# A change to a kernel

A Trainium2 kernel in raw Bass for eight cores. Each change is traced through the code before it is run; then its result is given, and at the end why.

## The inputs

The reference program's inputs, by name, type and shape, before any split over the cores:

~~~text
x: float32 [16, 56, 56, 384]
L0_conv_w_h: float32 [384, 384]
L0_conv_b_h: float32 [384]
L0_conv_w_c: float32 [384, 384]
L0_conv_b_c: float32 [384]
L0_conv_w_r1: float32 [384, 96]
L0_conv_b_r1: float32 [96]
L0_conv_w_r2: float32 [96, 1152]
L0_conv_b_r2: float32 [1152]
L0_conv_w_p: float32 [384, 384]
L0_conv_b_p: float32 [384]
~~~

## The kernel

This version passes the check below. Parts that the changes do not touch are left out, as marked.

~~~python
import numpy as np
import concourse.bass as bass
from concourse import mybir
from contextlib import ExitStack
WINDOW_W, WINDOW_C = 5, 20
LOW, HIGH = WINDOW_C // 2, WINDOW_C - WINDOW_C // 2 - 1
SHIFT_PERIOD = 8
SHIFTS = (-2, -1, 0, 1, 2, 1, 0, -1)
MOVED = tuple(r for r in range(SHIFT_PERIOD) if SHIFTS[r])
STILL = tuple(r for r in range(SHIFT_PERIOD) if not SHIFTS[r])
GROUPS = 32
EPS = 1e-5
TINY = 2.0 ** -63
P = 128
CORES = 8
ERF_TOP = (-2.72614225801306e-10, 2.77068142495902e-08, -2.10102402082508e-06, -5.69250639462346e-05,
           -7.34990630326855e-04, -2.95459980854025e-03, -1.60960333262415e-02)
ERF_LOW = (0.0, 0.0, -1.45660718464996e-05, -2.13374055278905e-04, -1.68282697438203e-03,
           -7.37332916720468e-03, -1.42647390514189e-02)
def geometry(shape):
    B, H, W, C = shape
    g = dict(B=B, H=H, W=W, C=C, KT=C // P, NPX=H * W, ROWS=8)
    g["PITCH"] = W + 2
    g["CHUNKS"] = H // g["ROWS"]
    g["CPX"] = g["ROWS"] * W
    return g
def edge_rows(C):
    KT, rows, at = C // P, [], 0
    for k in range(KT - 1):
        rows.append((k, P - LOW, LOW, at))
        at += LOW
    for k in range(1, KT):
        rows.append((k, 0, HIGH, at))
        at += HIGH
    return rows, at
def channel_slabs(C):
    KT, each = C // P, P // SHIFT_PERIOD
    def block(t, r):
        return [t * P + q * SHIFT_PERIOD + r for q in range(each)]
    last = [block(KT - 1, r) for r in MOVED]
    more = SHIFT_PERIOD - len(MOVED)
    slabs = [sum([block(t, r) for r in MOVED] + last[more * t:more * (t + 1)], []) for t in range(KT - 1)]
    rest = sum(last[more * (KT - 1):], [])
    return slabs, rest, [c for c in range(C) if c % SHIFT_PERIOD in STILL]
def constant_blob(g):
    C, KT, W, H = g["C"], g["KT"], g["W"], g["H"]
    blobs, at = ([], []), {}
    def put(name, a, blob=0):
        full = np.zeros((P, a.shape[1]), np.float32)
        full[:a.shape[0]] = a
        n = sum(b.shape[1] for b in blobs[blob])
        blobs[blob].append(full)
        at[name] = (n, n + a.shape[1])
# ... lines 54 to 61 left out
    for m, members in enumerate(slabs + [3 * rest]):
        for k in range(KT):
            near = same[k * P:(k + 1) * P][:, members]
            if near.any():
                put(f"slab{k}{m}", np.pad(near, ((0, 0), (0, P - len(members)))), 1)
    box = ((c[:, None] >= c[None, :] - LOW) & (c[:, None] <= c[None, :] + HIGH)).astype(np.float64)
    rows, _ = edge_rows(C)
    for m in range(KT):
        edge = np.zeros((P, P))
        for k, first, count, row in rows:
            if abs(k - m) == 1:
                part = box[k * P + first:k * P + first + count, m * P:(m + 1) * P]
                edge[row:row + count] = part
# ... lines 75 to 92 left out
    def __init__(self, eng, sem, per_image, image):
        self.eng, self.sem, self.per, self.base, self.k = eng, sem, per_image, per_image * image, 0
    def __call__(self, ins):
        self.k += 1
        ins.then_inc(self.sem, 1)
    def settle(self):
        self.eng.wait_ge(self.sem, self.base + self.k)
    def then(self, ins):
        self(ins)
        self.settle()
    def end(self):
        assert self.k == self.per, (self.k, self.per)
def build(nc, g, at, xP, whT, whsT, wcT, w_p, w_r1, w_r2, vecs, blob, ones, outP):
    f32, f16, bf16 = mybir.dt.float32, mybir.dt.float16, mybir.dt.bfloat16
    ALU, ACT, AX = mybir.AluOpType, mybir.ActivationFunctionType, mybir.AxisListType
    B, H, W, C, KT, NPX = (g[k] for k in ("B", "H", "W", "C", "KT", "NPX"))
    ROWS, CHUNKS, CPX, PITCH = (g[k] for k in ("ROWS", "CHUNKS", "CPX", "PITCH"))
    assert B == 2
    CQ = w_r1.shape[1]
    BANK = 512
    HALO = 2 * W
    SLAB = ROWS * PITCH
    LEAD = WINDOW_W
    ROW = LEAD + SLAB
    WS = 64.0
    GM = KT * CHUNKS
    NF = 2 * KT
    SLOT = (0, 1, 2, 0, 1, 2, 1)
    SLOTS = 3
    USES = [SLOT.count(s) for s in range(SLOTS)]
    slabs, rest, still = channel_slabs(C)
    FULL, REST = len(slabs), len(rest)
    REST_K = 3 * REST
    NH = FULL * P + REST_K
    EACH = P // SHIFT_PERIOD
    STILL_AT, STILL_STEP = STILL[0], STILL[1] - STILL[0]
    XG0, XG1, XH, XA = 14, 15, 12, 10
    READS = ((0, 1, 2, 3, 4, 5, 6), (6, 5, 4, 0, 1, 2, 3))
    STAGED = (4, 5, 6)
    EDGES, EDGE_N = edge_rows(C)
    LOWROW = P // 2
    EDGE_K = LOWROW + EDGE_N
    x_v = xP.rearrange("b n p (t q) -> b n p t q", t=KT)
    out_v = outP.rearrange("b n p (t q) -> b n p t q", t=KT)
    ctx = ExitStack()
    with ctx:
        def sb(name, shape, dt=f32):
            return ctx.enter_context(nc.sbuf_tensor(name, shape, dt))
        def sem(name):
            return ctx.enter_context(nc.semaphore(name))
        cst = sb("cst", [P, blob.shape[1]])
        one16 = sb("one16", [P, 2 * ones.shape[1]], bf16)
        parts = dict(wh=KT * (NH + len(still)), wcc=2 * KT * C, wp16=KT * C, wr2=KT * P * 3, r_h=KT * CQ, r_c=KT * CQ)
        arena = sb("arena", [P, sum(parts.values())])
        def part_of_arena(name):
            a = 0
            for other, n in parts.items():
                if other == name:
                    return arena[:, a:a + n]
                a += n
# ... lines 153 to 164 left out
        w16 = sb("w16", [P, B, NF, 2, C], f16)
# ... lines 166 to 171 left out
        x1 = sb("x1", [P, CHUNKS, KT, ROW])
# ... lines 173 to 177 left out
        edge = sb("edge", [P, 2, 2, SLAB])
        def ratio_rows(flat):
            return flat.rearrange("p (t n) -> p t n", t=KT)
        ratios = [ratio_rows(a) for a in (
            w16[:, 0, :, :, :].rearrange("p f k c -> p (f k c)").bitcast(f32)[:, 0:KT * ROW],
            xin[:, :, :, :].rearrange("p s t q -> p (s t q)")[:, 0:KT * ROW],
            stg_flat[:, KT * SLAB:KT * (SLAB + ROW)])]
        image1_sums = [ratio_rows(arena[:, c * KT * SLAB:(c + 1) * KT * SLAB]) for c in range(4)]
        image1_sums += [ratio_rows(stg_flat[:, 0:KT * SLAB])]
        image1_sums += [hl[:, :, part, 0:2 * SLAB].bitcast(f32) for part in range(2)]
        first_x = [xin[:, c, :, :] for c in range(2)]
        first_x += [sums[:, :, :, :, :].rearrange("p b q t n -> p (b q t n)")[
            :, c * KT * CPX:(c + 1) * KT * CPX].rearrange("p (t q) -> p t q", t=KT) for c in range(4)]
        first_x += [ratio_rows(stg_flat[:, 0:KT * CPX])]
        st0 = sb("st0", [P, KT, CHUNKS, 6])
        st1 = sb("st1", [P, KT, CHUNKS, 6])
        mp0 = sb("mp0", [P, KT, 3, 2])
        mp1 = sb("mp1", [P, KT, 3, 2])
        gs0 = sb("gs0", [P, 2 * KT, 2])
        gs1 = sb("gs1", [P, KT, 2])
        tmp0 = sb("tmp0", [P, 2 * KT])
        tmp1 = sb("tmp1", [P, KT])
# ... lines 200 to 225 left out
        yb = sb("yb", [P, KT])
# ... lines 227 to 229 left out
        ps_md = ctx.enter_context(nc.psum_tensor("ps_md", [P, 4, BANK], f32))
        ps_nums = ctx.enter_context(nc.psum_tensor("ps_nums", [P, KT, BANK], f32))
# ... lines 232 to 235 left out
        ps_p = ctx.enter_context(nc.psum_tensor("ps_p", [P, BANK], f32))
        fold_ps = [*ps_num, *ps_den]
        spare_edge = sh[:, :, :, :].rearrange("p s k n -> p (s k n)")
        E_N = 2 * SLAB
        second = ratio_rows(spare_edge[:, 4 * E_N:4 * E_N + 2 * KT * ROW].bitcast(f32))
        def squares(done):
            return second if done >= CHUNKS and (done - CHUNKS) % 2 == 0 else xq
        def squares_last(done):
            return max((d + 1 for d in range(done) if squares(d) is squares(done)), default=0)
# ... lines 245 to 249 left out
        def buffer(done):
            return buffers[done % 2 if done < CHUNKS else (2, 3, 1, 0)[(done - CHUNKS) % 4]]
        def window_sums(done):
            return buffer(done)[0][:, 0, :, :] if done < CHUNKS else image1_sums[done - CHUNKS]
        def last_use(done):
            return max((d for d in range(done) if buffer(d)[0] is buffer(done)[0]), default=None)
        def lent(t, start, n, parts=P):
            return x1_flat[0:parts, t * NPX + start:t * NPX + start + n]
        def by_tile(a):
            return a.rearrange("p (t n) -> p t n", t=KT)
        wh_in, wp_in = (by_tile(lent(n, 0, KT * C)) for n in range(2))
        wr1 = by_tile(lent(0, 2 * KT * C, KT * CQ))
        def k(name, parts=P):
            a, b = at[name]
            return cst[0:parts, a:b]
        def k16(name):
            a, b = at[name]
            return one16[:, a:b]
# ... lines 268 to 273 left out
        stat1_ps = ps_p[:, 96:96 + 6 * KT].rearrange("p (m s) -> p m s", s=6)
        def rows_of(a, lead):
            return a[:, lead:lead + SLAB].rearrange("p (r w) -> p r w", w=PITCH)[:, :, 0:W]
        def high(a):
            return a.bitcast(bf16).rearrange("p (n h) -> p n h", h=2)[:, :, 1]
        def windows(a):
            return a.rearrange("p (r w) -> p r w", w=PITCH)[:, :, WINDOW_W // 2:WINDOW_W // 2 + W]
        def shifted(eng, slot, times):
            eng.wait_ge(s_sh[slot], 16 * len(MOVES) * times)
            eng.wait_ge(s_shr[slot], 16 * len(REST_MOVES) * times)
        def folded(c):
            return (REST_K if c == FULL else P), (KT + c if c < KT else c - KT)
        def staged(img, d):
            return img > 0 and d in STAGED
        def x_chunk(img, d, part):
            if staged(img, d):
                return stg[:, STAGED.index(d), :, part, :]
            return hl[:, :, part, HALO + d * CPX:HALO + (d + 1) * CPX]
        def x_loaded(img, c):
            return xin[:, c % 2, :, :] if img else first_x[c]
        def x1_rows(kt, c):
            return rows_of(x1[:, c, kt, :], LEAD)
        def ratio_tile(done, n):
            return rows_of(ratio(done)[:, n, :], LEAD)
        def ratio_all(done):
            return ratio(done)[:, :, LEAD:ROW].rearrange("p t (r w) -> p t r w", w=PITCH)[:, :, :, 0:W]
        def all_pixels(banks):
            return banks[:, :, 0:CPX].rearrange("p t (r w) -> p t r w", w=W)
        def pixels(bank):
            return bank.rearrange("p (r w) -> p r w", w=W)
        def ratio(done):
            return ratios[done % len(ratios)]
        s_const = sem("small_const_loaded")
        s_big = sem("ident_and_band_loaded")
        s_edge = sem("edge_matrices_loaded")
# ... lines 309 to 363 left out
        s_fl = sem("fold_low")
        s_mm = sem("projected")
        s_yb = sem("mean_taken_off")
        s_me = sem("x1_written")
        s_st1 = sem("x1_stats_written")
        s_stc = sem("staged_copied")
        s_x1z = sem("x1_pads_cleared")
        s_rz = sem("ratio_pads_cleared")
        s_s = [sem(f"sums_written{b}") for b in range(B)]
        s_fix = sem("cut_sums_completed")
        s_q = sem("squares_written")
        s_qw = sem("square_sums_written")
        s_tap = sem("cut_windows_scaled")
        s_sq = sem("sums_squared")
        s_e = [sem(f"edges_copied{b}") for b in range(2)]
        s_ep = [sem(f"edges_copied_by_pool{b}") for b in range(2)]
        s_el = sem("edges_low_written")
        s_den = sem("den_ready")
        s_num = sem("num_ready")
        s_ln = sem("log_written")
        s_rec = sem("reciprocal_written")
# ... lines 385 to 389 left out
        def wait(eng, s, value):
            if value > 0:
                eng.wait_ge(s, value)
        ROUND_READ = ("read:0 read:1 read:2 read:3 read:4 read:5 read:6 moments0 lost norm0 hidden gate bias",)
        ROUND_FOLD = ("fold:0 late:5 fold:1 late:6 fold:2 fold:3 fold:4 fold:5",)
        ROUND_FIRST = (
# ... lines 396 to 398 left out
            "project:3.0 keep:3.0 read:4 project:3.1 keep:3.1 read:5 project:3.2 keep:3.2",
            "project:4.0 keep:4.0 read:6 project:4.1 keep:4.1 moments0 lost project:4.2 keep:4.2",
            "project:5.0 keep:5.0 norm0 project:5.1 keep:5.1 project:5.2 keep:5.2 hidden",
            "project:6.0 keep:6.0 gate shift:2 project:6.1 keep:6.1 bias project:6.2 keep:6.2",
        )
        ROUND_BOTH = (
            "staged moments1 fold:0 fold:1 norm1 fold:2 fold:3 fold:4 fold:5 clear square:0 fix:0 ssq:0 energy:0 edges:0 "
            "project:0.0 keep:0.0 square:1 project:0.1 keep:0.1 fix:1 project:0.2 keep:0.2 edge:0 ssq:1 energy:1 edges:1 "
            "window:0@2 project:1.0 keep:1.0 project:1.1 keep:1.1 project:1.2 keep:1.2 window:1@2 edge:1",
        ) + tuple(
            f"tile:{c}.0 tile:{c}.1 tile:{c}.2 window:{c + 2} square:{c + 2} project:{c + 2}.0 keep:{c + 2}.0 "
            f"fix:{c + 2} energy:{c + 2} project:{c + 2}.1 keep:{c + 2}.1 ssq:{c + 2} edges:{c + 2} "
            f"project:{c + 2}.2 keep:{c + 2}.2 " + (f"window:{c + 2}@2 edge:{c + 2}" if c < CHUNKS - 3 else "")
            for c in range(CHUNKS - 2))
        LEFT = CHUNKS - 2
        END = CHUNKS - 1
        ROUND_LAST = (
            f"moments1 tile:{LEFT}.0@1 norm1 tile:{LEFT}.1@1 square:0 edge:{END}@1 fix:0 tile:{LEFT}.2@1 ssq:0 energy:0 "
            f"edges:0 window:{END} tile:{END}.0@1 fix:1 square:1 edge:0 tile:{END}.1@1 tile:{END}.2@1 ssq:1 energy:1 "
            f"edges:1 fix:2 square:2",
        ) + tuple(f"dens:{c} nums:{c} logs:{c} energy:{c + 2} edge:{c + 1} ssq:{c + 2} edges:{c + 2} ratio:{c} "
                  f"fix:{c + 3} square:{c + 3}" for c in range(CHUNKS))
        BY_CHUNK = ("square", "window", "fix", "ssq", "energy", "edges", "edge", "tile", "dens", "nums", "logs", "ratio")
        def items(words, i):
            for word in " ".join(words).split():
                word, _, img = word.partition("@")
                what, _, at_ = word.partition(":")
                c, _, n = at_.partition(".")
                c, n = int(c or 0), int(n or 0)
                if what not in BY_CHUNK or c < CHUNKS:
                    yield (what, c, n), int(img or i)
        def rounds(do):
            for words, i in ((ROUND_READ, -1), (ROUND_FOLD, 0), (ROUND_FIRST, 0), (ROUND_BOTH, 1), (ROUND_LAST, 2)):
                for it, img in items(words, i):
                    do(it, img)
        BY_POOL = (0, 1, 2, 4)
        LATE = (5, 6)
        LAST_SLAB = [name for name in at if name.startswith("slab")][-1]
        block = ctx.enter_context(nc.Block())
        def shift(eng, i, c, moves, ready):
            same = [d for d in range(CHUNKS) if SLOT[d] == SLOT[c]]
            prev = [d for d in same if d < c]
            if prev:
                eng.wait_ge(s_mm, GM * i + KT * (prev[-1] + 1))
            elif i:
                eng.wait_ge(s_mm, GM * (i - 1) + KT * (same[-1] + 1))
            for place, row, parts, tiles, src_parts in moves:
                a = HALO + c * CPX - SHIFTS[place] * W
                eng.dma_start(sh[row:row + EACH, SLOT[c], parts, 2:2 + CPX],
                              hl[place:P:SHIFT_PERIOD, tiles, src_parts, a:a + CPX]).then_inc(ready[SLOT[c]], 16)
        MOVES, REST_MOVES = [], []
# ... lines 450 to 457 left out
        def shifts(eng, what, c, n, i, moves, ready):
            if what == "moments0" and i < 0:
                eng.wait_ge(s_pf, CHUNKS)
                eng.wait_ge(s_pl, len(BY_POOL))
                shift(eng, 0, 1, moves, ready)
            elif what == "hidden":
                eng.wait_ge(s_pad, i + 2)
                shift(eng, i + 1, 0, moves, ready)
                if i < 0:
                    shift(eng, 0, 2, moves, ready)
            elif what == "shift":
                eng.wait_ge(s_pf, CHUNKS * (i + 2))
                shift(eng, i + 1, c, moves, ready)
            elif what == "staged":
                shift(eng, i, 1, moves, ready)
            elif what == "project" and n == KT - 1:
                for d in [d for d in range(c + 1, CHUNKS) if SLOT[d] == SLOT[c]][:1]:
                    if i:
                        eng.wait_ge(s_stc, 16 * len(STAGED))
                    shift(eng, i, d, moves, ready)
        def copy_edges(eng, i, c, rows, copied):
            done = CHUNKS * (i - 1) + c
            if i == B:
                eng.wait_ge(s_zero, 3 + 1 + 2)
            wait(eng, s_el, done - 1)
            eng.wait_ge(s_sq, done + 1)
            eng.wait_ge(s_tap, done + 1)
            for kt, first, count, row in rows:
                eng.dma_start(buffer(done)[1][row:row + count, :, :],
                              buffer(done)[0][first:first + count, :, kt, :]).then_inc(copied[done % 2], 16)
        @block.sync
        def _(sp):
            def load_x(c):
                sp.dma_start(first_x[c], x_v[0, READS[0][c]]).then_inc(s_x0[c], 16)
            def load_w(dst, src, ready):
                sp.dma_start(dst, src.rearrange("(t p) n -> p t n", p=P)).then_inc(ready, 16)
            def load_ones(first, last, ready):
                a, b = at[first][0], at[last][1]
                sp.dma_start(one16[:, a:b].bitcast(f32), ones[:, a // 2:b // 2]).then_inc(ready, 16)
            for c in range(4):
                load_x(c)
# ... lines 499 to 501 left out
            small = at["small"][1]
            sp.dma_start(cst[:, 0:small], blob[:, 0:small]).then_inc(s_const, 16)
            sp.dma_start(vec[:, :], vecs).then_inc(s_vec, 16)
            for c in range(5, CHUNKS):
                load_x(c)
            load_ones("group00", LAST_SLAB, s_one)
            load_w(wc[:, :, :], wcT, s_wc)
            sp.dma_start(wr2, w_r2.rearrange("p (s n) -> p s n", s=3)).then_inc(s_w2, 16)
            load_w(wp_in, w_p, s_wp)
            load_w(wh[:, :, :], whsT, s_ws)
            sp.dma_start(cst[:, small:], blob[:, small:]).then_inc(s_big, 16)
            load_ones("edge0", f"edge{KT - 1}", s_edge)
            def do(it, i):
                what, c, n = it
                if what == "read" and i >= 0 and c + 2 < CHUNKS:
                    img = i + 1
                    sp.wait_ge(s_pf, CHUNKS * img + c + 1)
                    sp.dma_start(xin[:, c % 2, :, :], x_v[img, READS[img][c + 2]]).then_inc(s_x[c % 2], 16)
                elif what == "fold" and i == 0 and c == NF - 1:
                    sp.wait_ge(s_f, NF)
                    for r in range(2):
                        sp.dma_start(xin[:, r, :, :], x_v[1, READS[1][r]]).then_inc(s_x[r], 16)
                elif what == "staged":
                    sp.wait_ge(s_mm, GM * i)
                    for m, d in enumerate(STAGED):
                        a = HALO + d * CPX
                        sp.dma_start(hl[:, :, :, a:a + CPX], stg[:, m, :, :, :]).then_inc(s_stc, 16)
                elif what == "edges":
                    copy_edges(sp, i, c, EDGES if i < B else EDGES[0::2], s_e)
                elif what == "ratio" and c == CHUNKS - 1:
                    for kt in range(KT):
                        sp.wait_ge(s_out, kt + 1)
                        sp.dma_start(out_v[i - 1, c][:, kt, :],
                                     ratio(CHUNKS * (i - 1) + c)[:, kt, :]).then_inc(s_last, 16)
                elif what == "keep" and n == KT - 1 and (i, c) != (B - 1, CHUNKS - 1):
                    sp.wait_ge(s_me, GM * i + KT * (c + 1))
                    sp.dma_start(out_v[i, c], x1[:, c, :, :]).then_inc(s_st[c], 16)
                shifts(sp, what, c, n, i, MOVES, s_sh)
            rounds(do)
            for c in range(CHUNKS):
                sp.wait_ge(s_st[c], 16 * (B if c < CHUNKS - 1 else B - 1))
            for b in range(len(ratios)):
                sp.wait_ge(s_acc[b], 16 * len(range(b, CHUNKS * B - 1, len(ratios))))
            sp.wait_ge(s_last, 16 * KT)
        @block.gpsimd
        def _(pool):
            def clear_pads(a, done):
                nc.gpsimd.memset(a[:, :, 0:LEAD], 0.0).then_inc(done, 1)
                nc.gpsimd.memset(a[:, :, LEAD:ROW].rearrange("p m (r w) -> p m r w", w=PITCH)[:, :, :, W:PITCH],
                                 0.0).then_inc(done, 1)
            nc.gpsimd.memset(tinyc[:, :], TINY).then_inc(s_zero, 1)
            nc.gpsimd.memset(xq[:, :, :], 0.0).then_inc(s_zero, 1)
            nc.gpsimd.memset(edge[:, :, :, :], 0.0).then_inc(s_zero, 1)
            def do(it, i):
                what, c, n = it
                if what == "moments1" and i == B:
                    pool.wait_ge(s_mm, GM * B)
                    for free in [second, *(ed for _, ed in buffers[2:])]:
                        nc.gpsimd.memset(free, 0.0).then_inc(s_zero, 1)
                elif what == "clear":
                    pool.wait_ge(s_mm, GM)
                    pool.wait_ge(s_f, NF * B)
                    pool.wait_ge(s_stc, 16 * len(STAGED))
                    for r in ratios:
                        clear_pads(r, s_rz)
                elif what == "tile" and n == KT - 1:
                    done = CHUNKS * (i - 1) + c
                    pool.wait_ge(s_rat, KT * (done + 1))
                    pool.wait_ge(s_st[c], 16 * i)
                    pool.dma_start(out_v[i - 1, c], ratio(done), accum_op=ALU.add).then_inc(s_acc[done % len(ratios)], 16)
                elif what == "edges" and i == B:
                    copy_edges(pool, i, c, EDGES[1::2], s_ep)
                elif what == "ratio" and c < CHUNKS - 1:
                    done = CHUNKS * (i - 1) + c
                    pool.wait_ge(s_st[c], 16 * i)
                    pool.wait_ge(s_rat, GM + KT * (c + 1))
                    pool.dma_start(out_v[i - 1, c], ratio(done), accum_op=ALU.add).then_inc(s_acc[done % len(ratios)], 16)
                elif what == "read" and i < 0:
                    if c in BY_POOL:
                        pool.wait_ge(s_hi, c + 1)
                        nc.gpsimd.tensor_tensor(x_chunk(0, READS[0][c], 1), first_x[c], x_chunk(0, READS[0][c], 0),
                                                ALU.subtract).then_inc(s_pl, 1)
                elif what == "gate" and i < 0:
                    pool.wait_ge(s_sR, 3)
                    pool.wait_ge(s_wlo, 1)
                    clear_pads(x1[:, :, :, :].rearrange("p c t n -> p (c t) n"), s_x1z)
                shifts(pool, what, c, n, i, REST_MOVES, s_shr)
            rounds(do)
        def rstd_start(act, s_v, s_l, s_r, var, lnv, rs, i):
            act.wait_ge(s_v, i + 1)
            nc.scalar.activation(lnv[:, :], var[:, :], ACT.Ln).then_inc(s_l, 1)
            act.wait_ge(s_l, i + 1)
            nc.scalar.activation(rs[:, :], lnv[:, :], ACT.Exp, scale=-0.5).then_inc(s_r, 1)
        @block.scalar
        def _(act):
            nc.scalar.preload_act_table_set("natural_log_exp_and_others")
            def branch(s, dst, f):
                act.wait_ge(s_sR, 1 + 2 * s)
                nc.scalar.activation(dst[:, :, :], by_tile(ps_num[s][:, 0:KT * CQ]), ACT.Copy,
                                     scale=f).then_inc(s_rw, 1)
            def do(it, i):
# ... lines 603 to 650 left out
                elif what == "read":
# ... lines 652 to 660 left out
                    if img and not staged(img, d):
                        act.wait_ge(s_mm, GM * i + KT * (d + 1))
                        for e in ((0, 1) if d == 0 else (d + 1,)):
                            nth = sum(1 for f in range(e) if SLOT[f] == SLOT[e])
# ... lines 665 to 668 left out
                elif what == "keep":
                    m = KT * c + n
                    act.wait_ge(s_mm, GM * i + m + 1)
                    if c == 0:
                        act.wait_ge(s_yb, KT * i + n + 1)
                    if n == 0 and i:
                        act.wait_ge(s_st[c], 16)
                    if i:
                        act.wait_ge(s_s[0], KT * c + n + 1)
                        act.wait_ge(s_q, KT * c + n + 1)
                    a = 1 if c == 0 else 0
                    nc.scalar.activation(x1_rows(n, c), pixels(ps_m[m % 2][:, a:a + CPX]), ACT.Identity,
                                         bias=yb[:, n:n + 1], scale=1.0 / WS).then_inc(s_me, 1)
                elif what == "square":
                    done = CHUNKS * (i - 1) + c
                    act.wait_ge(s_c1, XG1 * i)
                    wait(act, s_qw, KT * squares_last(done))
                    if done == CHUNKS:
                        act.wait_ge(s_zero, 3 + 1 + 2)
                    for kt in range(KT):
                        nc.scalar.activation(rows_of(squares(done)[:, kt, :], LEAD), x1_rows(kt, c), ACT.Square,
                                             bias=nb1[:, kt:kt + 1], scale=rs1[:, kt:kt + 1]).then_inc(s_q, 1)
                elif what == "ssq":
                    done = CHUNKS * (i - 1) + c
                    act.wait_ge(s_fix, done + 1)
                    if i == B:
                        act.wait_ge(s_mm, GM * B)
                        if last_use(done) is not None:
                            act.wait_ge(s_num, KT * (last_use(done) + 1))
                    for kt in range(KT):
                        ins = nc.scalar.activation(buffer(done)[0][:, 0, kt, :], window_sums(done)[:, kt, :], ACT.Square,
                                                   bias=nb5[:, kt:kt + 1], scale=rs1[:, kt:kt + 1])
                    ins.then_inc(s_sq, 1)
                elif what == "tile":
                    done = CHUNKS * (i - 1) + c
# ... lines 704 to 734 left out
        def newton(step, var, rs, tmp):
            step.then(nc.vector.tensor_tensor(tmp[:, :], rs[:, :], rs[:, :], ALU.mult))
            step.then(nc.vector.scalar_tensor_tensor(tmp[:, :], var[:, :], -0.5, tmp[:, :], ALU.mult, ALU.mult))
            step.then(nc.vector.scalar_tensor_tensor(rs[:, :], tmp[:, :], 1.5, rs[:, :], ALU.add, ALU.mult))
        @block.vector
        def _(dve):
            chains = {}
            def bias_sum():
                dve.wait_ge(s_vec, 16)
                nc.vector.tensor_scalar(bias2[:, :], cols[:, 0, :], 2.0, None, ALU.mult).then_inc(s_sRc, 1)
                dve.wait_ge(s_sRc, 1)
                nc.vector.tensor_tensor(bias2[:, :], bias2[:, :], cols[:, 1, :], ALU.add).then_inc(s_sRc, 1)
            def setup():
                dve.wait_ge(s_sR, 2)
                nc.vector.tensor_tensor(hconst[:, :], hc_ps, br1[:, :], ALU.add).then_inc(s_sRc, 1)
                dve.wait_ge(s_sRc, 3)
            def in_parts(step, mp):
                halves = high(mp[:, :, :, :].rearrange("p t k s -> p (t k s)")).rearrange(
                    "p (t k s) -> p t k s", k=3, s=2)
                step.then(nc.vector.tensor_tensor(mp[:, :, 1, :], mp[:, :, 0, :], halves[:, :, 0, :], ALU.subtract))
                return nc.vector.tensor_tensor(mp[:, :, 2, :], mp[:, :, 1, :], halves[:, :, 1, :], ALU.subtract)
            def joined(step, gs, ps, share):
                step.then(nc.vector.tensor_reduce(gs[:, :, :], ps.rearrange("p m (k s) -> p m s k", s=2), AX.X,
                                                  ALU.add))
                step.then(nc.vector.tensor_scalar(gs[:, :, :], gs[:, :, :], share, None, ALU.mult))
            def moments(step, st, mp, tmp):
                for kt in range(KT):
                    ins = nc.vector.bn_aggr(mp[:, kt, 0, :], st[:, kt, :, :].rearrange("p c s -> p (c s)"))
                step.then(ins)
                step.then(nc.vector.tensor_tensor(tmp[:, 0:KT], mp[:, :, 0, 0], mp[:, :, 0, 0], ALU.mult))
                step.then(nc.vector.tensor_tensor(mp[:, :, 0, 1], mp[:, :, 0, 1], tmp[:, 0:KT], ALU.add))
            def do(it, i):
# ... lines 767 to 900 left out
                elif what == "fold":
                    m = fold_ps[c % len(fold_ps)]
                    if c >= KT:
                        dve.wait_ge(s_f, NF * i + c + 1)
                        dve.wait_ge(s_big, 16)
                        kt = c - KT
                        d = m[:, kt * P:(kt + 1) * P]
                        nc.vector.scalar_tensor_tensor(d, ident, sd0[:, kt:kt + 1], d, ALU.mult,
                                                       ALU.add).then_inc(s_fd, 1)
                    dve.wait_ge(s_fh, NF * i + c + 1)
                    n, q = folded(c)
                    a, b, part = (REST, 2 * REST, 0) if c == FULL else (0, n, 1)
                    nc.vector.scalar_tensor_tensor(w16[a:b, i, c, part, :], m[a:b, 0:C], rsw[a:b, q:q + 1],
                                                   w16[a:b, i, c, 0, :], ALU.mult, ALU.subtract).then_inc(s_fl, 1)
                elif what == "keep":
                    m = KT * c + n
                    if c == 0:
                        dve.wait_ge(s_mm, GM * i + m + 1)
                        wait(dve, s_me, GM * i)
                        dve.wait_ge(s_br, i + 1)
                        nc.vector.tensor_scalar(yb[:, n:n + 1], ps_m[m % 2][:, 0:1], -1.0 / WS, bsum[:, n:n + 1],
                                                ALU.mult, ALU.add).then_inc(s_yb, 1)
                    dve.wait_ge(s_me, GM * i + m + 1)
                    if m == 0:
                        dve.wait_ge(s_x1z, 2)
                    nc.vector.bn_stats(st1[:, n, c, :], x1[:, c, n, LEAD:ROW]).then_inc(s_st1, 1)
                elif what == "moments1":
                    j = i - 1
                    step = Steps(dve, s_c1, XG1, j)
                    dve.wait_ge(s_st1, GM * (j + 1))
                    moments(step, st1, mp1, tmp1)
                    in_parts(step, mp1).then_inc(s_m1, 1)
                    chains["x1"] = step
                elif what == "norm1":
                    j = i - 1
                    step = chains["x1"]
                    dve.wait_ge(s_g1, j + 1)
                    joined(step, gs1, stat1_ps, GROUPS / C * (SLAB / CPX))
                    step.then(nc.vector.tensor_tensor(var1[:, :], gs1[:, :, 0], gs1[:, :, 0], ALU.mult))
                    step.then(nc.vector.tensor_tensor(var1[:, :], gs1[:, :, 1], var1[:, :], ALU.subtract))
                    nc.vector.tensor_scalar(var1[:, :], var1[:, :], 0.0, EPS, ALU.max, ALU.add).then_inc(s_v1, 1)
                    dve.wait_ge(s_r1, j + 1)
                    newton(step, var1, rs1, tmp1)
                    step.then(nc.vector.tensor_tensor(nb1[:, :], gs1[:, :, 0], rs1[:, :], ALU.mult))
# ... lines 945 to 948 left out
                    step.settle()
                    step.end()
                elif what == "window":
                    done = CHUNKS * (i - 1) + c
                    dve.wait_ge(s_me, GM * (i - 1) + KT * (c + 1))
                    if done < 2:
                        dve.wait_ge(s_hi, CHUNKS)
                        dve.wait_ge(s_pl, len(BY_POOL))
                        dve.wait_ge(s_late, len(LATE))
                    elif done < CHUNKS:
                        dve.wait_ge(s_num, KT * (last_use(done) + 1))
                    elif done == CHUNKS:
                        dve.wait_ge(s_fl, NF * B)
                    for kt in range(KT):
                        nc.vector.tensor_tensor_scan(window_sums(done)[:, kt, :], x1[:, c, kt, LEAD:ROW],
                                                     x1[:, c, kt, 0:SLAB], 0.0, ALU.add,
                                                     ALU.subtract).then_inc(s_s[i - 1], 1)
                elif what == "fix":
                    done = CHUNKS * (i - 1) + c
# ... lines 968 to 975 left out
                elif what == "energy":
                    done = CHUNKS * (i - 1) + c
                    if i == B:
                        dve.wait_ge(s_mm, GM * B)
                        if last_use(done) is not None:
                            dve.wait_ge(s_num, KT * (last_use(done) + 1))
                    for kt in range(KT):
                        dve.wait_ge(s_q, KT * done + kt + 1)
                        nc.vector.tensor_tensor_scan(buffer(done)[0][:, 1, kt, :], squares(done)[:, kt, LEAD:ROW],
                                                     squares(done)[:, kt, 0:SLAB], 0.0, ALU.add,
                                                     ALU.subtract).then_inc(s_qw, 1)
                    dve.wait_ge(s_qw, KT * (done + 1))
                    cut = buffer(done)[0][:, 1, :, :].rearrange("p t (r w) -> p t r w", w=PITCH)
                    for side in range(2):
                        a = WINDOW_W // 2 + side * (W - 2)
                        ins = nc.vector.tensor_tensor(
                            cut[:, :, :, a:a + 2], cut[:, :, :, a:a + 2],
                            k("taps")[:, 2 * side:2 * side + 2].unsqueeze(1).unsqueeze(1).to_broadcast(
                                [P, KT, ROWS, 2]), ALU.mult)
                    ins.then_inc(s_tap, 1)
                elif what == "edge":
                    done = CHUNKS * (i - 1) + c
                    both = [d for d in range(done % 2, done + 1, 2)]
                    later = [d for d in both if d >= CHUNKS]
                    dve.wait_ge(s_e[done % 2], 16 * (len(EDGES) * (len(both) - len(later)) + len(EDGES[0::2]) * len(later)))
                    wait(dve, s_ep[done % 2], 16 * len(EDGES[1::2]) * len(later))
                    up, down = (buffer(done)[1][a:a + LOWROW, :, :].rearrange("p q n -> p (q n)") for a in (0, LOWROW))
                    nc.vector.tensor_tensor(high(down), up, high(up), ALU.subtract).then_inc(s_el, 1)
                elif what == "tile":
                    m = KT * (CHUNKS * (i - 1) + c) + n
# ... lines 1006 to 1010 left out
                elif what == "ratio":
                    done = CHUNKS * (i - 1) + c
                    dve.wait_ge(s_num, KT * (done + 1 if c < CHUNKS - 1 else done))
                    dve.wait_ge(s_rec, GM + c + (1 if c < CHUNKS - 1 else 0))
                    for n in range(KT):
                        if c == CHUNKS - 1:
                            dve.wait_ge(s_num, KT * done + n + 1)
                            dve.wait_ge(s_rec, GM + c + n + 1)
                        r = ratio_tile(done, n)
                        nc.vector.scalar_tensor_tensor(r, pixels(ps_num[n][:, 0:CPX]), TINY, r, ALU.add,
# ... lines 1021 to 1026 left out
        def _(pe):
            def group_moments(dst, mp, kinds):
                for q, (kind, m) in enumerate((kind, m) for kind in kinds for m in range(KT)):
                    near = [t for t in range(KT) if f"{kind}{t}{m}" in at]
                    for t in near:
                        last = nc.tensor.matmul(dst[:, q, :], k16(f"{kind}{t}{m}"),
                                                high(mp[:, t, :, :].rearrange("p k s -> p (k s)")),
                                                start=(t == near[0]), stop=(t == near[-1]))
                return last
            def branch(s, src):
                for n in range(KT):
                    for t in range(KT):
                        last = nc.tensor.matmul(ps_num[s][:, n * CQ:(n + 1) * CQ], src[:, t, n * P:(n + 1) * P],
                                                wr1[:, t, :], start=(t == 0), stop=(t == KT - 1))
                last.then_inc(s_sR, 1)
            def bank(done, n, q):
                if q:
                    return (ps_dens[:, n, :] if done >= CHUNKS else ps_den[(KT * done + n) % 2])[:, 0:CPX]
                return ps_num[n][:, 0:CPX]
            def own_channels(done, n, q):
                m = KT * done + n
                if done < CHUNKS and q:
                    wait(pe, s_ln, m - 1)
                elif done < CHUNKS:
                    wait(pe, s_rat, m - KT + 1)
                nc.tensor.matmul(bank(done, n, q), k("band32"), windows(buffer(done)[0][:, q, n, :]), start=True,
                                 stop=False)
            def near_channels(done, n, q):
                edges = buffer(done)[1]
                nc.tensor.matmul(bank(done, n, q), k16(f"edge{n}")[0:EDGE_K, :], windows(high(edges[0:EDGE_K, q, :])),
                                 start=False, stop=True).then_inc(s_den if q else s_num, 1)
            def keep_busy(times, a):
                for _ in range(times):
                    nc.tensor.matmul(ps_m[0][:, 0:CPX], a[:, 0:P], a[:, P:P + CPX], start=True, stop=True)
# ... lines 1061 to 1069 left out
            def do(it, i):
# ... lines 1071 to 1121 left out
                elif what == "project":
# ... lines 1123 to 1138 left out
                    for t, (f, wpart, xpart) in enumerate(terms):
                        if m == 0 and wpart == xpart:
                            pe.wait_ge(s_fl, NF * i + f + 1)
                        k_rows, _ = folded(f)
                        rhs = (sh[0:k_rows, SLOT[c], 2 * f + xpart, 2 - e:2 + CPX] if f < KT
# ... lines 1144 to 1146 left out
                    last.then_inc(s_mm, 1)
                elif what == "tile":
                    done = CHUNKS * (i - 1) + c
                    if n == 0:
                        pe.wait_ge(s_sq, done + 1)
                        pe.wait_ge(s_tap, done + 1)
                        if done == 0:
                            pe.wait_ge(s_fl, NF * B)
                            pe.wait_ge(s_big, 16)
                            pe.wait_ge(s_edge, 16)
                        pe.wait_ge(s_el, done + 1)
                    for q in (1, 0):
                        own_channels(done, n, q)
                        near_channels(done, n, q)
                elif what == "dens":
                    done = CHUNKS * (i - 1) + c
                    pe.wait_ge(s_tap, done + 1)
                    if c == 0:
                        pe.wait_ge(s_me, GM * B)
                    pe.wait_ge(s_ln, GM + c)
                    for n in range(KT):
                        own_channels(done, n, 1)
# ... lines 1169 to 1171 left out
                elif what == "nums":
                    done = CHUNKS * (i - 1) + c
                    pe.wait_ge(s_sq, done + 1)
                    pe.wait_ge(s_rat, GM + KT * c)
                    if c == CHUNKS - 1:
# ... lines 1177 to 1185 left out
def kernel(x, L0_conv_w_h, L0_conv_b_h, L0_conv_w_c, L0_conv_b_c, L0_conv_w_r1, L0_conv_b_r1, L0_conv_w_r2,
# ... lines 1187 to 1190 left out
    B, H, W, C = x.shape
# ... lines 1192 to 1194 left out
    n, KT, q = g["CHUNKS"], g["KT"], g["CPX"]
# ... lines 1196 to 1210 left out
    args = {name: nc.dram_tensor(f"in_{name}", a.shape, mybir.dt.from_np(a.dtype), kind="ExternalInput").ap()
            for name, a in cores[0].items()}
    row = WINDOW_W + g["ROWS"] * g["PITCH"]
    args["outP"] = nc.dram_tensor("out_xP", (per, n, P, KT * row), mybir.dt.float32, kind="ExternalOutput").ap()
    build(nc, g, at, **args)
    arrays = [{f"in_{name}": a for name, a in one.items()} for one in cores]
    done = run_bass_kernel_spmd(nc, arrays, core_ids=list(range(CORES))).results
# ... lines 1218 to 1221 left out
~~~

## The check

Each version is built for the chip and then run in the instruction-level simulator with its race detector on. The run must end, and the outputs must be finite and agree with the reference within bounds. A version can fail by a data race, a semaphore race, a deadlock, NaN or inf, wrong values, a read of memory that it has not written, or a refusal by the build. The simulator fills memory that was never written with NaN and refuses most reads of bytes that still belong to an earlier tile.

## Change 1, to the kernel above

~~~diff
--- before.py
+++ after.py
@@ -65,6 +65,7 @@
             if near.any():
                 put(f"slab{k}{m}", np.pad(near, ((0, 0), (0, P - len(members)))), 1)
     box = ((c[:, None] >= c[None, :] - LOW) & (c[:, None] <= c[None, :] + HIGH)).astype(np.float64)
+    put("band", box[0:P, 0:P], 1)
     rows, _ = edge_rows(C)
     for m in range(KT):
         edge = np.zeros((P, P))
@@ -126,7 +127,7 @@
     NH = FULL * P + REST_K
     EACH = P // SHIFT_PERIOD
     STILL_AT, STILL_STEP = STILL[0], STILL[1] - STILL[0]
-    XG0, XG1, XH, XA = 14, 15, 12, 10
+    XG0, XG1, XH, XA = 14, 14, 12, 10
     READS = ((0, 1, 2, 3, 4, 5, 6), (6, 5, 4, 0, 1, 2, 3))
     STAGED = (4, 5, 6)
     EDGES, EDGE_N = edge_rows(C)
@@ -185,12 +186,16 @@
         image1_sums = [ratio_rows(arena[:, c * KT * SLAB:(c + 1) * KT * SLAB]) for c in range(4)]
         image1_sums += [ratio_rows(stg_flat[:, 0:KT * SLAB])]
         image1_sums += [hl[:, :, part, 0:2 * SLAB].bitcast(f32) for part in range(2)]
+        low = [ratio_rows(a.bitcast(bf16)) for a in (
+            arena[:, 4 * KT * SLAB:4 * KT * SLAB + KT * SLAB // 2],
+            w16[:, 0, :, :, :].rearrange("p f k c -> p (f k c)").bitcast(f32)[:, KT * ROW:KT * ROW + KT * SLAB // 2])]
         first_x = [xin[:, c, :, :] for c in range(2)]
         first_x += [sums[:, :, :, :, :].rearrange("p b q t n -> p (b q t n)")[
             :, c * KT * CPX:(c + 1) * KT * CPX].rearrange("p (t q) -> p t q", t=KT) for c in range(4)]
         first_x += [ratio_rows(stg_flat[:, 0:KT * CPX])]
         st0 = sb("st0", [P, KT, CHUNKS, 6])
-        st1 = sb("st1", [P, KT, CHUNKS, 6])
+        st1 = sb("st1", [P, KT, 2, CHUNKS])
+        squared = sb("squared", [P, CPX], bf16)
         mp0 = sb("mp0", [P, KT, 3, 2])
         mp1 = sb("mp1", [P, KT, 3, 2])
         gs0 = sb("gs0", [P, 2 * KT, 2])
@@ -375,6 +380,7 @@
         s_qw = sem("square_sums_written")
         s_tap = sem("cut_windows_scaled")
         s_sq = sem("sums_squared")
+        s_lo = sem("num_sums_low_written")
         s_e = [sem(f"edges_copied{b}") for b in range(2)]
         s_ep = [sem(f"edges_copied_by_pool{b}") for b in range(2)]
         s_el = sem("edges_low_written")
@@ -402,13 +408,13 @@
             "project:6.0 keep:6.0 gate shift:2 project:6.1 keep:6.1 bias project:6.2 keep:6.2",
         )
         ROUND_BOTH = (
-            "staged moments1 fold:0 fold:1 norm1 fold:2 fold:3 fold:4 fold:5 clear square:0 fix:0 ssq:0 energy:0 edges:0 "
-            "project:0.0 keep:0.0 square:1 project:0.1 keep:0.1 fix:1 project:0.2 keep:0.2 edge:0 ssq:1 energy:1 edges:1 "
+            "staged moments1 fold:0 fold:1 norm1 fold:2 fold:3 fold:4 fold:5 clear square:0 fix:0 ssq:0 energy:0 low:0 edges:0 "
+            "project:0.0 keep:0.0 square:1 project:0.1 keep:0.1 fix:1 project:0.2 keep:0.2 edge:0 ssq:1 energy:1 edges:1 low:1 "
             "window:0@2 project:1.0 keep:1.0 project:1.1 keep:1.1 project:1.2 keep:1.2 window:1@2 edge:1",
         ) + tuple(
             f"tile:{c}.0 tile:{c}.1 tile:{c}.2 window:{c + 2} square:{c + 2} project:{c + 2}.0 keep:{c + 2}.0 "
             f"fix:{c + 2} energy:{c + 2} project:{c + 2}.1 keep:{c + 2}.1 ssq:{c + 2} edges:{c + 2} "
-            f"project:{c + 2}.2 keep:{c + 2}.2 " + (f"window:{c + 2}@2 edge:{c + 2}" if c < CHUNKS - 3 else "")
+            f"project:{c + 2}.2 keep:{c + 2}.2 low:{c + 2} " + (f"window:{c + 2}@2 edge:{c + 2}" if c < CHUNKS - 3 else "")
             for c in range(CHUNKS - 2))
         LEFT = CHUNKS - 2
         END = CHUNKS - 1
@@ -418,7 +424,7 @@
             f"edges:1 fix:2 square:2",
         ) + tuple(f"dens:{c} nums:{c} logs:{c} energy:{c + 2} edge:{c + 1} ssq:{c + 2} edges:{c + 2} ratio:{c} "
                   f"fix:{c + 3} square:{c + 3}" for c in range(CHUNKS))
-        BY_CHUNK = ("square", "window", "fix", "ssq", "energy", "edges", "edge", "tile", "dens", "nums", "logs", "ratio")
+        BY_CHUNK = ("low", "square", "window", "fix", "ssq", "energy", "edges", "edge", "tile", "dens", "nums", "logs", "ratio")
         def items(words, i):
             for word in " ".join(words).split():
                 word, _, img = word.partition("@")
@@ -510,7 +516,7 @@
             load_w(wp_in, w_p, s_wp)
             load_w(wh[:, :, :], whsT, s_ws)
             sp.dma_start(cst[:, small:], blob[:, small:]).then_inc(s_big, 16)
-            load_ones("edge0", f"edge{KT - 1}", s_edge)
+            load_ones("band", f"edge{KT - 1}", s_edge)
             def do(it, i):
                 what, c, n = it
                 if what == "read" and i >= 0 and c + 2 < CHUNKS:
@@ -535,6 +541,7 @@
                                      ratio(CHUNKS * (i - 1) + c)[:, kt, :]).then_inc(s_last, 16)
                 elif what == "keep" and n == KT - 1 and (i, c) != (B - 1, CHUNKS - 1):
                     sp.wait_ge(s_me, GM * i + KT * (c + 1))
+                    sp.wait_ge(s_x1z, 2)
                     sp.dma_start(out_v[i, c], x1[:, c, :, :]).then_inc(s_st[c], 16)
                 shifts(sp, what, c, n, i, MOVES, s_sh)
             rounds(do)
@@ -678,7 +685,11 @@
                         act.wait_ge(s_q, KT * c + n + 1)
                     a = 1 if c == 0 else 0
                     nc.scalar.activation(x1_rows(n, c), pixels(ps_m[m % 2][:, a:a + CPX]), ACT.Identity,
-                                         bias=yb[:, n:n + 1], scale=1.0 / WS).then_inc(s_me, 1)
+                                         bias=yb[:, n:n + 1], scale=1.0 / WS,
+                                         accum_out=st1[:, n, 0, c:c + 1]).then_inc(s_me, 1)
+                    act.wait_ge(s_me, GM * i + m + 1)
+                    nc.scalar.activation(pixels(squared[:, :]), x1_rows(n, c), ACT.Square,
+                                         accum_out=st1[:, n, 1, c:c + 1]).then_inc(s_st1, 1)
                 elif what == "square":
                     done = CHUNKS * (i - 1) + c
                     act.wait_ge(s_c1, XG1 * i)
@@ -920,22 +931,19 @@
                         dve.wait_ge(s_br, i + 1)
                         nc.vector.tensor_scalar(yb[:, n:n + 1], ps_m[m % 2][:, 0:1], -1.0 / WS, bsum[:, n:n + 1],
                                                 ALU.mult, ALU.add).then_inc(s_yb, 1)
-                    dve.wait_ge(s_me, GM * i + m + 1)
-                    if m == 0:
-                        dve.wait_ge(s_x1z, 2)
-                    nc.vector.bn_stats(st1[:, n, c, :], x1[:, c, n, LEAD:ROW]).then_inc(s_st1, 1)
                 elif what == "moments1":
                     j = i - 1
                     step = Steps(dve, s_c1, XG1, j)
                     dve.wait_ge(s_st1, GM * (j + 1))
-                    moments(step, st1, mp1, tmp1)
+                    step.then(nc.vector.tensor_reduce(mp1[:, :, 0, :], st1[:, :, :, :], AX.X, ALU.add))
+                    step.then(nc.vector.tensor_scalar(mp1[:, :, 0, :], mp1[:, :, 0, :], 1.0 / NPX, None, ALU.mult))
                     in_parts(step, mp1).then_inc(s_m1, 1)
                     chains["x1"] = step
                 elif what == "norm1":
                     j = i - 1
                     step = chains["x1"]
                     dve.wait_ge(s_g1, j + 1)
-                    joined(step, gs1, stat1_ps, GROUPS / C * (SLAB / CPX))
+                    joined(step, gs1, stat1_ps, GROUPS / C)
                     step.then(nc.vector.tensor_tensor(var1[:, :], gs1[:, :, 0], gs1[:, :, 0], ALU.mult))
                     step.then(nc.vector.tensor_tensor(var1[:, :], gs1[:, :, 1], var1[:, :], ALU.subtract))
                     nc.vector.tensor_scalar(var1[:, :], var1[:, :], 0.0, EPS, ALU.max, ALU.add).then_inc(s_v1, 1)
@@ -952,6 +960,7 @@
                     done = CHUNKS * (i - 1) + c
                     dve.wait_ge(s_me, GM * (i - 1) + KT * (c + 1))
                     if done < 2:
+                        dve.wait_ge(s_x1z, 2)
                         dve.wait_ge(s_hi, CHUNKS)
                         dve.wait_ge(s_pl, len(BY_POOL))
                         dve.wait_ge(s_late, len(LATE))
@@ -993,6 +1002,13 @@
                             k("taps")[:, 2 * side:2 * side + 2].unsqueeze(1).unsqueeze(1).to_broadcast(
                                 [P, KT, ROWS, 2]), ALU.mult)
                     ins.then_inc(s_tap, 1)
+                elif what == "low":
+                    done = CHUNKS * (i - 1) + c
+                    dve.wait_ge(s_sq, done + 1)
+                    dve.wait_ge(s_fl, NF * B)
+                    S = buffer(done)[0][:, 0, :, :].rearrange("p t n -> p (t n)")
+                    nc.vector.tensor_tensor(low[done % 2].rearrange("p t n -> p (t n)"), S, high(S),
+                                            ALU.subtract).then_inc(s_lo, 1)
                 elif what == "edge":
                     done = CHUNKS * (i - 1) + c
                     both = [d for d in range(done % 2, done + 1, 2)]
@@ -1049,8 +1065,13 @@
                     wait(pe, s_ln, m - 1)
                 elif done < CHUNKS:
                     wait(pe, s_rat, m - KT + 1)
-                nc.tensor.matmul(bank(done, n, q), k("band32"), windows(buffer(done)[0][:, q, n, :]), start=True,
-                                 stop=False)
+                S = buffer(done)[0]
+                if done < CHUNKS and q == 0:
+                    nc.tensor.matmul(bank(done, n, q), k16("band"), windows(high(S[:, q, n, :])), start=True, stop=False)
+                    nc.tensor.matmul(bank(done, n, q), k16("band"), windows(low[done % 2][:, n, :]), start=False,
+                                     stop=False)
+                else:
+                    nc.tensor.matmul(bank(done, n, q), k("band32"), windows(S[:, q, n, :]), start=True, stop=False)
             def near_channels(done, n, q):
                 edges = buffer(done)[1]
                 nc.tensor.matmul(bank(done, n, q), k16(f"edge{n}")[0:EDGE_K, :], windows(high(edges[0:EDGE_K, q, :])),
@@ -1150,6 +1171,8 @@
                     if n == 0:
                         pe.wait_ge(s_sq, done + 1)
                         pe.wait_ge(s_tap, done + 1)
+                        if done < CHUNKS:
+                            pe.wait_ge(s_lo, done + 1)
                         if done == 0:
                             pe.wait_ge(s_fl, NF * B)
                             pe.wait_ge(s_big, 16)
~~~

### Trace

**Step 1: inventory, in diff order.**
- `put("band", box[0:P, 0:P], 1)`: 128 more columns in blob 1 (`one16`), before the edge matrices.
- `XG1` goes from 15 to 14, the per-image step count on `s_c1`.
- `low`: two bf16 views, over the tail of `arena` and over `w16[:, 0]`.
- `st1` becomes `[P, KT, 2, CHUNKS]`; `squared` is a new `[P, CPX]` bf16 tensor.
- `s_lo` is a new semaphore.
- `low:c` words enter ROUND_BOTH and BY_CHUNK.
- `load_ones` for `s_edge` now begins at `band`.
- SP `keep` gains a wait on `s_x1z`.
- ACT `keep` gains two `accum_out`s, a self-wait and a Square; `s_st1` moves to ACT.
- DVE `keep` loses `bn_stats` and its waits on `s_me` and `s_x1z`.
- `moments1` becomes a reduce and a scale; the `norm1` share loses `SLAB / CPX`.
- DVE `window` waits on `s_x1z` when done < 2.
- DVE `low` writes `low[done % 2]`.
- PE `own_channels` runs two bf16 matmuls for q = 0, done < CHUNKS; PE `tile` waits on `s_lo`.

**Step 2: sizes.** The round words give CHUNKS = 7 and KT = 3, so C = 384 and H = 56. With W = 56: CPX = 448, PITCH = 58, SLAB = 464, ROW = 469. MOVED has 6 residues, so there are 2 slabs, REST = 32, NH = 352 and 96 still channels. Net growth is 256 + 896 − 336 = 816 bytes per partition. The full SBUF sum cannot be formed from the printed lines.

**Step 3: does `band` hold the right matrix, loaded in time?** `box` rows are inputs and columns outputs, the orientation the edge matrices use, and 0/1 is exact in bf16. Band-to-edge is one range if the left-out lines put the edges next in blob 1, which the old `load_ones("edge0", ...)` suggests. LAST_SLAB is still the last slab name. PE waits `s_edge, 16` at done 0 before its first `k16("band")`. Closed, apart from constant_blob lines left out.

**Step 4: does the step count match?** Old: 3 in `moments`, 1 in `in_parts`, 11 later, giving 15. New: 2 + 1 + 11 = 14. The base also uses XG1, and ACT waits `XG1 * i`. The assertion in `end()` holds.

**Step 5: are the statistics the same?** `st1[:, n, 0, c]` is a row sum and `[n, 1, c]` a sum of squares. Reducing X over 7 chunks gives `[P, 3, 2]`, the shape of `mp1[:, :, 0, :]`; times 1/NPX this is mean and E[x²]. The old form averaged over SLAB with zero pads and corrected by SLAB/CPX; both corrections are gone together. The bf16 `squared` does not limit the sum: the Trainium skill (ScalarE activation tables) says the accumulator adds the fp32 results. The values agree.

**Step 6: `st1` and `squared` hazards.** Image 1's first write to `st1` is keep:0.0, after `s_yb` ≥ 4. DVE issues that yb after image 0's `moments1`, whose steps settled. DVE reads at `s_st1` ≥ 21, then 42, all 21 keeps per image. Each Square of `squared` follows a wait on a later ACT completion in the same queue, so the previous Square has ended. Its `x1` input is covered by the self-wait `s_me` ≥ GM·i + m + 1. No race here.

**Step 7: what did the removed waits protect?** yb for image 1 keeps `wait(dve, s_me, GM * i)`. ACT reads a PSUM bank only after `s_yb`, and DVE's next yb read is in the other bank. Windows wait on `s_me` explicitly: window:5@2 (done 12), which writes over `hl`, waits 21 + 18 = 39. Pads: SP had been held through DVE's `s_x1z` and yb; it now waits itself. Windows 0 and 1 wait too, and later windows are on the same queue. DVE's `read` lines are left out; a reliance on the old `s_me` wait there cannot be checked.

**Step 8: does `low[0]` fit, and is its memory dead?** It starts at 4·1392 = 5568 and takes 696 floats, to 6264. The arena is 1344 + 2304 + 1152 + 1152 + 6·CQ. With CQ = 96, this is 6528 and the view fits. `image1_sums[3]` ends at 5568, so they are disjoint. The covered bytes are the end of wr2, and r_h and r_c, used by hidden and gate of image 1 before its folds. DVE waits `s_fl, NF * B` = 12, after PE folds that follow those matmuls in program order. Closed on that chain.

**Step 9: `low[1]`.** `w16[:, 0]` holds 6·2·384 f16 = 2304 floats. `ratios[0]` ends at 1407; `low[1]` is 1407 to 2103, inside and disjoint. Could image 0's projection still read it? `s_sq` ≥ 2 depends on `rs1`, hence on `s_st1` ≥ 21, `s_me` and `s_mm` ≥ 21. PE's last image 0 projection is complete.

**Step 10: production and reuse of `low`.** done 0: DVE waits `s_sq` ≥ 1, writes all 1392 elements and raises `s_lo` to 1; PE tile:0 needs 1. done 2: low:2 overwrites `low[0]`, but DVE window:2 already waited `s_num` ≥ 3, raised by tile 0's last num matmul after its `low` reads. done 6: window:6 waits `s_num` ≥ 15, low:6 brings `s_lo` to 7, and tile:6@1 needs 7. The sums are next overwritten by a DVE window or, in the last round, by ACT after an `s_num` wait, which implies `s_lo`. Ordered throughout.

**Step 11: can the new wait close a cycle?** At low:c+2 DVE waits for ACT ssq:c+2, which needs fix:c+2, earlier on DVE. ACT before it needs tile c, whose PE waits need low:c and edge:c, also earlier on DVE. At low:0, fix:0 precedes it and no yb is needed by ssq:0. SP's wait on `s_x1z` depends on Pool's gate of round −1, which needs no output DMA. No cycle.

**Step 12: operands.** Both new matmuls are bf16 by bf16; N is 448, one bank. The group is start=True, then False, then the edge matmul with stop=True, so `has_written` adds the parts. `high(S)` truncates and `low` rounds the remainder, about 2^-16 relative, the split the edges already have. The DVE subtract mixes fp32 and bf16 inputs from SBUF on all partitions, which the engine converts. `accum_out` is a `[P, 1]` fp32 SBUF operand; Square already runs in this kernel. The Trainium skill (ScalarE: Activation LUTs) allows an accumulator output but does not say whether it overwrites or adds. An addition onto unwritten `st1` would be a read of memory that it has not written; nothing printed indicates that.

**Step 13: weighing.** No printed line yields a fault. The riskiest new access is the reuse of `low[done % 2]`, closed by the window's `dve.wait_ge(s_num, KT * (last_use(done) + 1))`. Residual risks are the `accum_out` meaning, the SBUF total and the left-out DVE lines. The forecast is a pass.

Verdict before the run: it passes the check (chance of passing: 77 in 100).

### Result

The version passed the check. It also gave the right result on a Trainium2 chip.

## Why change 1 passed

A near version read memory that it had not written, or went out of bounds:

~~~text
RuntimeError: Attempt to read data for sbuf tensor one16 (id: 7) accessed memory that's uninitialized
~~~

From that version to this one:

~~~diff
--- before.py
+++ after.py
@@ -517,5 +517,5 @@
             load_w(wh[:, :, :], whsT, s_ws)
             sp.dma_start(cst[:, small:], blob[:, small:]).then_inc(s_big, 16)
-            load_ones("edge0", f"edge{KT - 1}", s_edge)
+            load_ones("band", f"edge{KT - 1}", s_edge)
             def do(it, i):
                 what, c, n = it
~~~

The place most likely to break is the new weight operand `k16("band")`. `put("band", box[0:P, 0:P], 1)` adds 128 columns to blob 1 directly after the slab matrices. `load_ones("group00", LAST_SLAB, s_one)` ends at the last name starting with `slab`, so it does not bring `band` in. The only printed load that covers these columns is `load_ones("band", f"edge{KT - 1}", s_edge)`, whose range runs from the start of `band` to the end of the last edge matrix. PE waits `pe.wait_ge(s_edge, 16)` at done 0, before `own_channels` reads `band`.

In the near version the load began at `edge0`. The wait was still met, but the 128 columns between the last slab and `edge0` were never written. The message names uninitialized data in `one16`, and the load's first name is the only difference. That the reader was the first `k16("band")` matmul is likely; the message names no instruction. The rule comes from the code and the message: a completed semaphore does not cover columns that no DMA carries.

The split operand itself holds because `low[done % 2]` is written before `s_lo`, which PE waits for. It is rewritten only behind the window's wait `dve.wait_ge(s_num, KT * (last_use(done) + 1))`.

The trace in hindsight. The forecast was right. Step 3 decided it: it asked whether `band` is loaded in time and tied it to the `s_edge` load and wait. Recounted and holding: 816 bytes of growth, 14 steps, the view 5568 to 6264, `low[1]` from 1407 to 2103, `s_num` at 3 and 15, `s_lo` at 7.

Step 8 took CQ = 96 and step 2 took W = 56, as the printed input shapes give; the sizes and offsets above rest on them. Steps 3 and 7 leaned on left-out lines. Steps 4 and 10 did so without saying it: `norm1` prints only 8 of the 11 later steps, and the list `buffers` is not printed. The result settles for this run the doubts on the SBUF total, on `accum_out` over unwritten `st1`, and on the left-out DVE `read` lines. The correct chip result supports the accumulator use there too.

To carry over. When a constant is added to a blob that several DMAs load by name range, find the range that contains its columns and check that its first reader waits for that DMA's semaphore; a wait that is met says nothing about columns between two ranges.
